# A change to a kernel

A Trainium2 kernel in raw Bass. Each change is traced through the code before it is run; then its result is given, and at the end why.

## The inputs

From the reference program:

~~~python
kernel_name = 'mk_vit_tower_postln_d1_tok_img768_r4_eac02f'
~~~

The reference program's inputs, by name, type and shape:

~~~text
x: float32 [16, 96, 96, 3]
L0_tok_W: float32 [768, 192]
L0_tok_b: float32 [192]
L0_attn_w_qkv: float32 [2304, 192]
L0_attn_w_out: float32 [192, 768]
L0_attn_b_out: float32 [192]
L0_attn_scale: float32 [12]
L0_ffn_Wr: float32 [192, 8]
L0_ffn_br: float32 [8]
L0_ffn_Wgu: float32 [8, 192, 384]
L0_ffn_bgu: float32 [8, 384]
L0_ffn_Wd: float32 [8, 192, 192]
L0_ffn_bd: float32 [8, 192]
~~~

## The kernel

This version passes the check below. Parts that the changes do not touch are left out, as marked.

~~~python
import math
import concourse.bass as bass
from concourse import mybir
from contextlib import ExitStack
D = 192
DA, DB = 128, 64
PD, NC = 768, 6
B, SEQ = 16, 36
T = B * SEQ
TH = T // 2
H, DH = 12, 64
NP = H // 2
# ... lines 13 to 15 left out
IMG = 3
GRP = IMG * SEQ
SIZES = [GRP] * (B // IMG) + [SEQ * (B % IMG)] * (B % IMG > 0)
# ... lines 19 to 24 stand in the diff
ALPHA, LIMIT = 1.702, 7.0
GLU_LIMIT = LIMIT / (1.0 + math.exp(-ALPHA * LIMIT))
MASKED = -2.0 ** 126
C_TOKB, C_BOUT, C_SCALE, C_BR, C_BGU, C_IOTA, C_WR, C_BD = 0, 2, 4, 10, 18, 42, 50, 66
C_SMALL = C_BD + D
TD = 96
# ... lines 31 to 35 left out
def vit_layer(nc, xw_in, w_qkv_a, w_qkv_b, w_out, w_gu_a, w_gu_b, w_down, small, out):
# ... lines 37 to 41 left out
    with ctx:
        def sb(name, shape, dt=f32):
            return ctx.enter_context(nc.sbuf_tensor(name, shape, dt))
# ... lines 45 to 59 left out
        V = reg_x[:, 0:NG * PD].rearrange("p (g n) -> p g n", g=NG)
        reg_q = sb("reg_q", [128, 2 * NP * T])
        qk = reg_q[:, :].rearrange("p (m n) -> p m n", m=2 * NP)
# ... lines 63 to 71 left out
        Pr = reg_p[:, 0:12 * GRP].rearrange("p (k n) -> p k n", k=2)
        PT = reg_p[:, 12 * GRP:24 * GRP].rearrange("p (k n) -> p k n", k=2)
        Pr2 = sb("Pr2", [128, 6 * GRP])
        wout = sb("wout", [128, NP, D])
        sm = sb("sm", [128, C_SMALL])
        hT = sb("hT", [128, 3, T], f32r)
        hb = sb("hb", [128, 2, T])
        rnorm = sb("rnorm", [128, 2, T])
        oT = sb("oT", [128, 2, NP, GRP])
# ... lines 81 to 87 stand in the diff
        zvar = sb("zvar", [128, 2, 3])
        zrstd = sb("zrstd", [128, 2, 3])
        znb = sb("znb", [128, 3])
        ident = sb("ident", [128, 128])
        fold = sb("fold", [128, 128])
        minus_r = sb("minus_r", [128, 128], f32r)
        ident_r = sb("ident_r", [128, 128], f32r)
        onehot = sb("onehot", [128, E * 128], f32r)
# ... lines 96 to 102 stand in the diff
        bup1 = sb("bup1", [128, NT])
        tbo = sb("tbo", [128, 2])
        small_eps = sb("small_eps", [128, 1])
        warm = sb("warm", [128, 1])
        half = sb("half", [128, 1])
        euler = sb("euler", [128, 1])
# ... lines 109 to 115 left out
        lg = sb("lg", [128, 8])
        top = sb("top", [128, 8])
        top_i = sb("top_i", [128, 8], u32)
# ... lines 119 to 125 stand in the diff
        def two(ap):
# ... lines 127 to 132 stand in the diff
        (s_filler, s_fill, s_sel, s_const, s_smprep, s_smhi, s_xhi, s_xlo, s_whi, s_wlod, s_wlop, s_tok, s_hthi, s_htlo, s_hb,
         s_qk, s_sq, s_raw, s_ssq, s_ssk, s_fold, s_root, s_eps0, s_rec0, s_r0, s_nln, s_r, s_v, s_vev, s_qn, s_kn0, s_kn,
         s_s, s_mx, s_sub, s_e, s_sum, s_rinv, s_p, s_pt, s_ptev, s_pv, s_oev, s_op,
         s_st, s_mv, s_ve, s_rstd, s_h1, s_ht, s_h1hi, s_h1lo, s_lgm, s_lg, s_top, s_gap, s_ti, s_idx, s_egap,
         s_rs, s_p1, s_far, s_p2, s_w2, s_wt, s_w2hi, s_w2lo,
         s_gm, s_um, s_bm, s_glu, s_u, s_b, s_act, s_ahi, s_alo, s_alod, s_dn, s_z, s_zd, s_zt, s_zs,
         s_zst, s_zmv, s_zve, s_zrstd, s_znb, s_res) = [
            sem(n) for n in (
                "s_filler s_fill s_sel s_const s_smprep s_smhi s_xhi s_xlo s_whi s_wlod s_wlop s_tok s_hthi s_htlo s_hb "
                "s_qk s_sq s_raw s_ssq s_ssk s_fold s_root s_eps0 s_rec0 s_r0 s_nln s_r s_v s_vev s_qn s_kn0 s_kn "
                "s_s s_mx s_sub s_e s_sum s_rinv s_p s_pt s_ptev s_pv s_oev s_op "
                "s_st s_mv s_ve s_rstd s_h1 s_ht s_h1hi s_h1lo s_lgm s_lg s_top s_gap s_ti s_idx s_egap "
                "s_rs s_p1 s_far s_p2 s_w2 s_wt s_w2hi s_w2lo "
# ... lines 146 to 173 left out
        uses = [("qk", m) for m in range(10)] + [("sum", 0), ("qk", 10), ("qk", 11), ("v", 0), ("v", 1), ("sum", 1)]
        uses += [("v", g) for g in range(2, NG)]
        slot = {use: 2 * (n % 4) for n, use in enumerate(uses)}
        def slot_read(use):
# ... lines 178 to 180 left out
            kind, j = uses[n - 4]
# ... lines 182 to 195 stand in the diff
        def e_bank(n):
# ... lines 197 to 201 left out
        def _(sp):
            for c in range(NC):
                sp.dma_start(xs[:, c], xw_in[c]).then_inc(s_x[c], 16)
                if c == 0:
                    sp.dma_start(sm[:, :], small).then_inc(s_small, 16)
            for k in range(len(pieces)):
# ... lines 208 to 211 left out
                if k == 5:
                    sp.dma_start(wout[:, :, :], w_out).then_inc(s_wo, 16)
            for j in range(6):
                sp.wait_ge(s_res, j + 1)
                sp.dma_start(out[TD * j:TD * j + TD, :], res[0:TD, j, :]).then_inc(s_out, 16)
# ... lines 217 to 225 stand in the diff
                pool.wait_ge(s_sel, n)
                nc.gpsimd.affine_select(out=ap, in_=ap, compare_op=ALU.not_equal, fill=value, base=base,
                                        pattern=pattern, channel_multiplier=1).then_inc(s_sel, 1)
            nc.gpsimd.affine_select(out=ident[:, :], in_=ident[:, :], compare_op=ALU.not_equal, fill=1.0, base=0,
# ... lines 230 to 233 left out
            for i in range(2):
                fill(mask_lf.rearrange("p (a n) -> p a n", a=IMG), -64 * i, [[-1, IMG], [0, SEQ]], 1.0, 3 + 2 * i)
                fill(mask_rf.rearrange("p (h a n) -> p h a n", h=HB, a=IMG), -64 * i, [[0, HB], [-1, IMG], [0, SEQ]],
# ... lines 237 to 240 left out
            def w_lo(k):
# ... lines 242 to 244 left out
                if k in P_WD:
# ... lines 246 to 249 left out
                    nc.gpsimd.tensor_tensor(wd[:, c:c + 4, 192:256], raw[:, :, DA:D], f(wd[:, c:c + 4, 128:192]),
                                            ALU.subtract).then_inc(s_wlop, 1)
                else:
                    dst = piece_dst(k)
                    if k >= 8:
                        pool.wait_ge(s_v, NG)
# ... lines 256 to 265 left out
            def k_norm(g):
                n, o = SIZES[g], OFFS[g]
                kk = qk[:, NP:2 * NP, o:o + n]
# ... lines 269 to 271 left out
                nc.gpsimd.tensor_tensor(kk, kk, rnorm[:, 1:2, o:o + n].to_broadcast([128, NP, n]),
                                        ALU.mult).then_inc(s_kn, 1)
            def probs(u):
                n = SIZES[u // 2]
# ... lines 276 to 279 left out
            def root(g, n, ve, done):
# ... lines 281 to 287 stand in the diff
                pool.wait_ge(s_zve, a + 1)
                nc.gpsimd.tensor_tensor(zrstd[0:TD, a, :], zvar[0:TD, a, :], half[0:TD, :].to_broadcast([TD, 3]),
                                        ALU.pow).then_inc(s_zrstd, 1)
            def act_lo(n):
                pool.wait_ge(s_ahi, n + 1)
                nc.gpsimd.tensor_tensor(acts[:, n % NACT, 1], act_f[:, n % 4], f(acts[:, n % NACT, 0]),
                                        ALU.subtract).then_inc(s_alo, 1)
            pool.wait_ge(s_qn, 1)
            w_lo(6)
            pool.wait_ge(s_kn0, 1)
# ... lines 298 to 326 stand in the diff
                    z_root(0)
            z_root(1)
        @block.scalar
        def _(act):
            def x_hi(c):
                act.wait_ge(s_x[c], 16)
                nc.scalar.activation(xw[:, c, 0, :], xs[:, c, :], ACT.Copy).then_inc(s_xhi, 1)
            def w_hi(k):
                act.wait_ge(*arrival(k))
                raw = raw_piece(k)
                if k in P_WD:
                    c = 4 * P_WD.index(k)
                    dst = wd[:, c:c + 4, 0:D]
                    raw = raw.rearrange("p (c n) -> p c n", c=4)
                else:
                    dst = piece_dst(k)[:, 0, :]
                    if k >= 8:
                        act.wait_ge(s_v, NG)
                nc.scalar.activation(dst, raw, ACT.Copy).then_inc(s_whi, 1)
            act.wait_ge(s_small, 16)
            nc.scalar.activation(small_hi[:, :], sm[:, C_WR:C_SMALL], ACT.Copy).then_inc(s_smhi, 1)
# ... lines 348 to 351 left out
            for t in range(2):
                act.wait_ge(s_tok, t + 1)
                nc.scalar.activation(two(hT[:, t]), halves(4 + 2 * t), ACT.Identity,
                                     bias=sm[:, C_TOKB + t:C_TOKB + t + 1]).then_inc(s_hthi, 1)
# ... lines 356 to 362 left out
            def square(m):
                act.wait_ge(s_qk, m + 1)
                if 4 <= m % NP:
                    act.wait_ge(s_ssk if m >= NP else s_ssq, m % NP - 3)
# ... lines 367 to 369 left out
                nc.scalar.activation(two(dst), halves(slot["qk", m]), ACT.Square).then_inc(s_sq, 1)
            def root(t):
                act.wait_ge(s_fold, t + 1)
                nc.scalar.activation(two(rnorm[:, t]), halves(slot["sum", t]), ACT.Sqrt).then_inc(s_root, 1)
            def first_root(t):
                act.wait_ge(s_rec0, t + 1)
                nc.scalar.activation(rnorm[:, t, 0:GRP], rnorm[:, t, 0:GRP], ACT.Sqrt).then_inc(s_r0, 1)
# ... lines 377 to 380 left out
            def norm_exp(t):
                act.wait_ge(s_nln, t + 1)
                nc.scalar.activation(rnorm[:, t, GRP:T], rnorm[:, t, GRP:T], ACT.Exp, scale=-0.5).then_inc(s_r, 1)
            def v_evac(g):
# ... lines 385 to 388 left out
                nc.scalar.activation(V[0:n, g].rearrange("p (a n) -> p a n", a=2),
                                     ps[0:n, slot["v", g]:slot["v", g] + 2, 0:PD // 2], ACT.Copy).then_inc(s_vev, 1)
# ... lines 391 to 395 left out
            nc.scalar.activation(warm[:, :], sm[:, C_SCALE:C_SCALE + 1], ACT.Sqrt)
            act.wait_ge(s_const, 1)
            root(0)
# ... lines 399 to 403 left out
            root(1)
# ... lines 405 to 410 left out
            def exps(u):
                n = SIZES[u // 2]
# ... lines 413 to 416 left out
                nc.scalar.activation(probabilities(u)[0:n, 0:6 * n].rearrange("p (b n) -> p b n", b=2),
                                     ps[0:n, b:b + 2, 0:HB * n], ACT.Exp).then_inc(s_e, 1)
            def pt_evac(u):
                n = SIZES[u // 2]
                act.wait_ge(s_pt, u + 1)
                if u >= 2:
                    act.wait_ge(s_pv, u - 1)
                nc.scalar.activation(PT[0:n, u % 2, 0:6 * n].rearrange("p (b n) -> p b n", b=2),
                                     ps[0:n, 4:6, 0:HB * n], ACT.Copy).then_inc(s_ptev, 1)
            def o_evac(u):
# ... lines 427 to 445 stand in the diff
                    act.wait_ge(s_w2, 2 * g)
                nc.scalar.activation(rt[0:n, 0:2], top_i[0:n, 0:2], ACT.Copy).then_inc(s_idx, 1)
                act.wait_ge(s_idx, g + 1)
                for j in range(2):
                    nc.scalar.activation(far[0:n, j, :], iota, ACT.Abs, bias=rt[0:n, j:j + 1], scale=-1.0)\
                        .then_inc(s_far, 1)
                act.wait_ge(s_p1, g + 1)
# ... lines 453 to 468 stand in the diff
                act.wait_ge(s_gm, n + 1)
                if n >= 4:
                    act.wait_ge(s_act, n - 3)
                nc.scalar.activation(glu[:, n % 4], ps[:, e_bank(n), 0:TH], ACT.Gelu_apprx_sigmoid,
                                     bias=sm[:, cg:cg + 1]).then_inc(s_glu, 1)
            def act_hi(n):
                act.wait_ge(s_act, n + 1)
                if n >= NACT:
                    act.wait_ge(s_dn, n - NACT + 1)
                nc.scalar.activation(acts[:, n % NACT, 0], act_f[:, n % 4], ACT.Copy).then_inc(s_ahi, 1)
# ... lines 479 to 483 left out
            def z_copy(a):
# ... lines 485 to 487 left out
                nc.scalar.activation(zT[:, 0], ps[:, ACC, 0:TH], ACT.Copy).then_inc(s_z, 1)
            def z_evac():
                act.wait_ge(s_zt, 1)
                nc.scalar.activation(zs[0:TD, 0:2, :], ps[0:TD, z_bank(0), 0:2 * D].rearrange("p (i n) -> p i n", i=2),
                                     ACT.Copy).then_inc(s_zs, 1)
# ... lines 493 to 507 stand in the diff
                if k >= 6:
# ... lines 509 to 551 stand in the diff
                    z_evac()
# ... lines 553 to 557 left out
        def _(dve):
# ... lines 559 to 569 left out
            nc.vector.reciprocal(inv_scale[:, :], sm[:, C_SCALE:C_SCALE + NP]).then_inc(s_smprep, 1)
            nc.vector.tensor_scalar_add(bup1[:, :], sm[:, C_BGU:C_BGU + 2 * NT].rearrange(
                "p (s u k) -> p s u k", s=NPAIR, u=2)[:, :, 1], 1.0).then_inc(s_smprep, 1)
            nc.vector.tensor_tensor(tbo[:, :], sm[:, C_TOKB:C_TOKB + 2], sm[:, C_BOUT:C_BOUT + 2],
                                    ALU.add).then_inc(s_smprep, 1)
            dve.wait_ge(s_smhi, 1)
            nc.vector.tensor_tensor(small_lo[:, :], sm[:, C_WR:C_SMALL], f(small_hi[:, :]),
# ... lines 577 to 583 left out
            nc.vector.scalar_tensor_tensor(out=two(hT[:, 2]), in0=halves(4), scalar=sm[:, C_TOKB:C_TOKB + 1],
                                           in1=two(f(hT[:, 0])), op0=ALU.add, op1=ALU.subtract).then_inc(s_htlo, 1)
            dve.wait_ge(s_hthi, 2)
            nc.vector.scalar_tensor_tensor(out=two(hT[up, 1]), in0=ps[up, 6:8, 0:TH],
                                           scalar=sm[up, C_TOKB + 1:C_TOKB + 2], in1=two(f(hT[up, 1])),
# ... lines 589 to 594 left out
            nc.vector.tensor_copy(mask_r[:, :], mask_rf).then_inc(s_const, 1)
            def raw(m):
                dve.wait_ge(s_sq, m + 1)
                if m < NP:
                    nc.vector.tensor_scalar(two(qk[:, m]), halves(slot["qk", m]), inv_scale[:, m:m + 1], None,
                                            ALU.mult).then_inc(s_raw, 1)
                else:
                    nc.vector.tensor_copy(two(qk[:, m]), halves(slot["qk", m])).then_inc(s_raw, 1)
# ... lines 603 to 609 left out
            def first_norm(t):
                dve.wait_ge(s_root, t + 1)
                nc.vector.tensor_scalar_add(rnorm[:, t, 0:GRP], rnorm[:, t, 0:GRP], NORM_EPS).then_inc(s_eps0, 1)
                dve.wait_ge(s_eps0, t + 1)
                nc.vector.reciprocal(rnorm[:, t, 0:GRP], rnorm[:, t, 0:GRP]).then_inc(s_rec0, 1)
            def q_norm(g):
                n, o = SIZES[g], OFFS[g]
                qq = qk[:, 0:NP, o:o + n]
                if g == 0:
                    dve.wait_ge(s_r0, 1)
                    dve.wait_ge(s_raw, NP)
# ... lines 621 to 638 left out
            for m in range(1, 12):
                raw(m)
                if m < NP:
# ... lines 642 to 650 left out
            def row_max(u):
                n = SIZES[u // 2]
# ... lines 653 to 656 left out
                nc.vector.reduce_max(mx_r[0:n, u % 2, :].rearrange("p (b h) -> p b h", b=2),
                                     ps[0:n, b:b + 2, 0:HB * n].rearrange("p b (h j) -> p b h j", h=HB),
                                     X).then_inc(s_mx, 1)
            def sum_recip(u):
                n = SIZES[u // 2]
# ... lines 662 to 669 left out
            def statistics(g, src, st_done, mv_done, ve_done):
# ... lines 671 to 673 left out
                nc.vector.bn_aggr(mv[0:n, :], stats[0:n, :]).then_inc(mv_done, 1)
# ... lines 675 to 687 stand in the diff
                nc.vector.tensor_scalar(h1[0:n, g % 2, 0:D], ps[0:n, L_BANK, 0:D], mv[0:n, 0:1], rstd[0:n, 0:1],
                                        ALU.subtract, ALU.mult).then_inc(s_h1, 1)
# ... lines 690 to 708 stand in the diff
                if g >= 1:
                    dve.wait_ge(s_w2, 2 * g)
                nc.vector.tensor_scalar(rt[0:n, 2:3], top[0:n, 1:2], top[0:n, 0:1], None, ALU.subtract)\
# ... lines 712 to 727 stand in the diff
                dve.wait_ge(s_um, n + 1)
                if n >= 4:
                    dve.wait_ge(s_act, n - 3)
                nc.vector.tensor_scalar(upw[:, n % 4], ps[:, e_bank(n) + 1, 0:TH], bup1[:, c:c + 1], LIMIT + 1,
                                        ALU.add, ALU.min).then_inc(s_u, 1)
# ... lines 733 to 737 left out
            def expert_in(n):
                up_in(n)
# ... lines 740 to 748 left out
            def act_lo(n):
                dve.wait_ge(s_ahi, n + 1)
                nc.vector.tensor_tensor(acts[:, n % NACT, 1], act_f[:, n % 4], f(acts[:, n % NACT, 0]),
                                        ALU.subtract).then_inc(s_alod, 1)
# ... lines 753 to 757 left out
            def z_tile(a, i):
                if a == 0:
                    return zs[0:TD, i, :]
                return ps[0:TD, z_bank(1) + i // 2, D * (i % 2):D * (i % 2) + D]
# ... lines 762 to 778 left out
            row_max(0)
# ... lines 780 to 850 stand in the diff
                    expert_act(n - 1)
                if n < NT + 4:
                    up_in(n)
                    weigh(n - 1)
# ... lines 855 to 862 stand in the diff
                    ln2_stats(0, n - NT - 6)
# ... lines 864 to 869 left out
            act_lo(2 * NT - 2)
            act_lo(2 * NT - 1)
# ... lines 872 to 877 left out
        def _(pe):
# ... lines 879 to 885 stand in the diff
            for t in range(2):
# ... lines 887 to 889 left out
            for c in range(1, NC):
                hi, lo = xw[:, c, 0], xw[:, c, 1]
                pe.wait_ge(s_xhi, c)
                for t in range(2):
                    for wx, px in ((hi, hi), (hi, lo), (lo, hi)):
                        if t == 0 and wx is hi and px is lo:
                            pe.wait_ge(s_xlo, c)
                        for a in range(2):
                            last = mm(ps[:, 4 + 2 * t + a, 0:TH], wx[:, T + 128 * t:T + 128 * t + 128],
                                      px[:, TH * a:TH * a + TH], start=False,
                                      stop=(c == NC - 1 and wx is lo))
                    if c == NC - 1:
                        last.then_inc(s_tok, 1)
            def wide(bank, w_a, w_b, x, a):
                cols = slice(TH * a, TH * a + TH)
                out_ap = ps[:, bank, 0:TH]
                mm(out_ap, w_a(0), x[:, 0, cols], start=True, stop=False)
                mm(out_ap, w_a(1), x[:, 0, cols], start=False, stop=False)
                mm(out_ap, w_a(0), x[:, 2, cols], start=False, stop=False)
                mm(out_ap, w_b(0), x[:, 1, cols], start=False, stop=False)
                return mm(out_ap, w_b(1), x[:, 1, cols], start=False, stop=True)
            def first_qk():
# ... lines 912 to 924 left out
                for k in range(2):
                    for a in range(2):
                        last = mm(ps[:, a, 0:TH], wb[:, k, 0:128], hT[:, 1, TH * a:TH * a + TH], start=False,
                                  stop=(k == 1))
                last.then_inc(s_qk, 1)
            def qk_unit(m):
# ... lines 931 to 936 left out
                if slot_read(("qk", m)):
                    pe.wait_ge(*slot_read(("qk", m)))
                for a in range(2):
                    last = wide(slot["qk", m] + a, lambda k: wqkv[:, s, 0, k, cols],
                                lambda k: wqkv[:, s, 1, k, cols], hT, a)
                last.then_inc(s_qk, 1)
            def norm_sum(t):
# ... lines 944 to 946 left out
                for a in range(2):
                    last = mm(ps[:, slot["sum", t] + a, 0:TH], fold[:, :], ss[:, t, TH * a:TH * a + TH],
                              start=True, stop=True)
                last.then_inc(s_fold, 1)
            def v_proj(g):
# ... lines 952 to 956 left out
                for a in range(2):
                    cols = slice(PD // 2 * a, PD // 2 * (a + 1))
                    out_ap = ps[0:n, slot["v", g] + a, 0:PD // 2]
# ... lines 960 to 963 left out
                    last = mm(out_ap, hT[:, 1, tok], wqkv[:, 2, 1, 1, cols], start=False, stop=True)
                last.then_inc(s_v, 1)
# ... lines 966 to 977 left out
            def scores(u):
# ... lines 979 to 997 left out
                for m in range(3):
                    for i in range(2):
                        r = slice(64 * i, 64 * i + 64)
                        last = mm(ps[0:n, b + i, m * n:(m + 1) * n], qk[r, 3 * j + m, o:o + n],
                                  qk[r, NP + 3 * j + m, o:o + n], start=False, stop=False, skip_group_check=True)
                last.then_inc(s_s, 1)
            def subtract_max(u):
                n = SIZES[u // 2]
                b = s_bank(u)
                pe.wait_ge(s_mx, u + 1)
                for i in range(2):
                    last = mm(ps[0:n, b + i, 0:HB * n], minus_r[0:n, 0:n],
                              mx_r[0:n, u % 2, HB * i:HB * i + HB].unsqueeze(2).to_broadcast([n, HB, n]),
                              start=False, stop=True, skip_group_check=True)
                last.then_inc(s_sub, 1)
            def p_transpose(u):
                n = SIZES[u // 2]
                if u == 0:
                    pe.wait_ge(s_vev, NG - 1)
                else:
                    pe.wait_ge(s_ptev, u)
                pe.wait_ge(s_p, u + 1)
                for i in range(2):
                    for m in range(3):
                        last = nc.tensor.transpose(ps[0:n, 4 + i, m * n:(m + 1) * n],
                                                   probabilities(u)[0:n, (3 * i + m) * n:(3 * i + m + 1) * n], ident[0:n, 0:n])
                last.then_inc(s_pt, 1)
            def weighted(u):
                g, j = divmod(u, 2)
                n = SIZES[g]
                pe.wait_ge(s_ptev, u + 1)
                if u == 0:
# ... lines 1030 to 1039 stand in the diff
                        last = mm(ps[64 * i:64 * i + 64, O_BANK, m * n:(m + 1) * n], V[0:n, g, c:c + 64],
# ... lines 1041 to 1097 stand in the diff
                b = e_bank(n)
                if n == 0:
# ... lines 1100 to 1106 stand in the diff
                if place(n) - 2 == Z0_AT:
                    pe.wait_ge(s_zs, 2)
                for u in range(2):
                    if back:
                        pe.wait_ge((s_glu, s_u)[u], back[0] + 1)
                    part = slice(384 * u + 128 * k, 384 * u + 128 * k + 128)
                    last = wide(b + u, lambda j: wgu[:, gu_place(s), 0, j, part],
                                lambda j: wgu[:, gu_place(s), 1, j, part], h1T, a)
                    last.then_inc((s_gm, s_um)[u], 1)
            def spread(n):
                a, c = divmod(n, NT)
# ... lines 1118 to 1129 stand in the diff
            def expert(n):
                gate_up(n)
                spread(n)
# ... lines 1133 to 1141 stand in the diff
                mm(ps[:, ACC, 0:TH], ident_r[:, :], h1T[:, 0, cols], start=True, stop=False, skip_group_check=True)
                mm(ps[:, ACC, 0:TH], ident_r[:, :], h1T[:, 2, cols], start=False, stop=False, skip_group_check=True)
                mm(ps[:, ACC + 1, 0:TH], ident_r[:, :], h1T[:, 1, cols], start=True, stop=False, skip_group_check=True)
                for part in (bd_hi, bd_lo):
                    mm(ps[:, ACC, 0:TH], part[:, 0:DA], w2T[:, cols], start=False, stop=False, skip_group_check=True)
                    mm(ps[0:64, ACC + 1, 0:TH], part[:, DA:D], w2T[:, cols], start=False, stop=False,
# ... lines 1148 to 1161 left out
            def z_tiles(a):
# ... lines 1163 to 1171 left out
                for i in range(3):
                    o = D * (i % 2)
                    tok = slice(TD * i, TD * i + TD)
                    nc.tensor.transpose(ps[0:TD, b + i // 2, o:o + DA], zT[:, 0, tok], ident[:, :])
                    last = mm(ps[0:TD, b + i // 2, o + DA:o + D], zT[:, 1, tok], fold[:, 0:DB], start=True, stop=True)
                last.then_inc(s_zt, 1)
            scores(0)
            v_proj(4)
            for k in range(0, NU):
                subtract_max(k)
                if k + 1 < NU:
# ... lines 1183 to 1185 left out
                if k >= 3:
# ... lines 1187 to 1239 stand in the diff
            down(6)
            for n in range(10, 2 * NT):
                if n == NT + 4:
                    residual(1)
                    spread(n - 1)
# ... lines 1245 to 1252 stand in the diff
                    down(n - 4)
# ... lines 1254 to 1256 left out
def kernel(x, L0_tok_W, L0_tok_b, L0_attn_w_qkv, L0_attn_w_out, L0_attn_b_out, L0_attn_scale, L0_ffn_Wr, L0_ffn_br,
# ... lines 1258 to 1265 left out
    w_tok = arr(L0_tok_W).reshape(NC, 128, D)
    xw = np.concatenate([xT, w_tok, w_tok[:, :, DA:]], axis=2)
    wqkvT = arr(L0_attn_w_qkv).T.reshape(D, 3, PD).transpose(1, 0, 2)
    w_outT = arr(L0_attn_w_out).T.reshape(NC, 128, D).transpose(1, 0, 2)
    def tiles(a):
# ... lines 1271 to 1273 left out
        rest = a[..., DA:].transpose(0, 1, 3, 2, 4).reshape(lead, NPAIR, 2, 2 * DB)
        return np.concatenate([full, rest], axis=3).reshape(lead, NPAIR, 6 * 128)
    w_gu = tiles(arr(L0_ffn_Wgu).transpose(1, 0, 2).reshape(D, E * 2 * FI)).transpose(1, 0, 2)
    b_gu = tiles(arr(L0_ffn_bgu).reshape(1, E * 2 * FI)).reshape(NPAIR * 6, 128).T
    wd = arr(L0_ffn_Wd).reshape(NPAIR, 2, FI, D)
    wd = np.concatenate([wd[:, :, :DA].reshape(NPAIR, 2 * DA, D), wd[:, :, DA:].reshape(NPAIR, 2 * DB, D)], axis=1)
    wd = wd.reshape(3, 4, 128, D).transpose(0, 2, 1, 3).reshape(3, 128, 4 * D)
    small = np.zeros((128, C_SMALL), np.float32)
    for col, vec in ((C_TOKB, arr(L0_tok_b)), (C_BOUT, arr(L0_attn_b_out))):
        small[:, col] = vec[:DA]
        small[:DB, col + 1] = small[DB:, col + 1] = vec[DA:]
    small[:, C_SCALE:C_SCALE + NP] = np.repeat(arr(L0_attn_scale).reshape(NP, 2).T, DH, axis=0)
    small[:, C_BR:C_BR + E] = arr(L0_ffn_br)
# ... lines 1287 to 1298 left out
        aps.append(nc.dram_tensor(name, a.shape, mybir.dt.float32, kind="ExternalInput").ap())
# ... lines 1300 to 1303 left out
~~~

## The check

Each version is built for the chip and then run in the instruction-level simulator with its race detector on. The run must end, and the outputs must be finite and agree with the reference within bounds. A version can fail by a data race, a semaphore race, a deadlock, NaN or inf, wrong values, a read of memory that it has not written, or a refusal by the build. The simulator fills memory that was never written with NaN and refuses most reads of bytes that still belong to an earlier tile.

## Change 1, to the kernel above

~~~diff
--- before.py
+++ after.py
@@ -19,6 +19,10 @@
 OFFS = [GRP * g for g in range(len(SIZES))]
 NG = len(SIZES)
 NU = 2 * NG
+TSIZES = [GRP, GRP, GRP, 124, 128]
+TOFFS = [0, GRP, 2 * GRP, 3 * GRP, 3 * GRP + 124]
+NTT = len(TSIZES)
+LATE = 3
 BANK = 512
 HB = 3
 LN_EPS, NORM_EPS = 1e-5, 1e-8
@@ -81,7 +85,9 @@
         onehot_f = oT[:, :, :, :].rearrange("p a m n -> p (a m n)")[:, 0:E * 128]
         mask_lf = rnorm[:, 0, 0:GRP]
         mask_rf = rnorm[:, 1, 0:HB * GRP]
-        h1 = sb("h1", [128, 2, D + DB])
+        reg_h = sb("reg_h", [128, 2 * (D + DB)])
+        h1 = reg_h[:, :].rearrange("p (a n) -> p a n", a=2)
+        filler = reg_h[:, 0:BANK // 2].bitcast(bf16)
         w2T = sb("w2T", [128, T], f32r)
         zstats = sb("zstats", [128, 3, 6])
         zmv = sb("zmv", [128, 2, 3, 2])
@@ -96,7 +102,6 @@
         small_hi = sb("small_hi", [128, 16 + D], f32r)
         small_lo = sb("small_lo", [128, 16 + D], f32r)
         bd_hi, bd_lo = small_hi[:, 16:16 + D], small_lo[:, 16:16 + D]
-        filler = sb("filler", [128, BANK], bf16)
         mask_l = sb("mask_l", [128, GRP], bf16)
         mask_r = sb("mask_r", [128, HB * GRP], bf16)
         inv_scale = sb("inv_scale", [128, NP])
@@ -119,7 +124,7 @@
         rt = sb("rt", [128, 8])
         far = sb("far", [128, 2, 8])
         p2 = sb("p2", [128, 2])
-        w2 = sb("w2", [128, 128])
+        w2 = sb("w2", [128, 3, 128])
         ps = ctx.enter_context(nc.psum_tensor("ps", [128, 8, BANK], f32))
         def halves(bank):
             return ps[:, bank:bank + 2, 0:TH]
@@ -127,6 +132,17 @@
             return ap.rearrange("p (a n) -> p a n", a=2)
         def probabilities(u):
             return (Pr[:, 0], Pr[:, 1], Pr2)[u % 3]
+        def o_tiles(g):
+            if g < LATE:
+                return oT[:, g % 2, :, 0:SIZES[g]]
+            o = OFFS[g] - OFFS[LATE]
+            return qk[:, NP:2 * NP, o:o + SIZES[g]]
+        def o_stationary(i, m):
+            if i < LATE:
+                return oT[:, i % 2, m, 0:TSIZES[i]]
+            o = TOFFS[i] - TOFFS[LATE]
+            return qk[:, NP + m, o:o + TSIZES[i]]
+        W_BATCH = [(0, 1, 2), (3, 4)]
         s_x = [sem(f"s_x{i}") for i in range(NC)]
         s_piece = [sem(f"s_piece{i}") for i in range(17)]
         (s_small, s_wo, s_out) = [sem(n) for n in ("s_small", "s_wo", "s_out")]
@@ -182,14 +198,14 @@
             return {"qk": s_raw, "sum": s_root, "v": s_vev}[kind], j + 1
         def s_bank(u):
             return 2 * (u % 2)
-        O_BANK, W_COL = 6, HB * GRP
-        L_BANK, HT_COL, LG_COL = 7, 0, W_COL + GRP
+        O_BANK = 6
+        L_BANK, HT_COL, LG_COL = 7, 0, 500
         ACC = 4
         B_BANK = O_BANK
         def ht_bank(g):
             return O_BANK if g < 4 else L_BANK
-        def wt_bank(g):
-            return O_BANK if g == 2 else L_BANK
+        def wt_bank(b):
+            return (O_BANK, L_BANK)[b]
         def place(n):
             return n if n < Z0_AT else n + 1
         Z0_AT = NT + 4
@@ -217,9 +233,9 @@
             sp.wait_ge(s_out, 16 * 6)
         @block.gpsimd
         def _(pool):
-            nc.gpsimd.memset(filler[:, :], 0.0).then_inc(s_filler, 1)
+            nc.gpsimd.memset(filler, 0.0).then_inc(s_filler, 1)
             for t, value in ((ident[:, :], 0.0), (fold[:, :], 0.0), (onehot_f, 0.0), (mask_lf, 0.0),
-                             (half[:, :], -0.5), (euler[:, :], math.e), (w2[:, :], 0.0), (mask_rf, MASKED)):
+                             (half[:, :], -0.5), (euler[:, :], math.e), (w2[:, :, :], 0.0), (mask_rf, MASKED)):
                 nc.gpsimd.memset(t, value).then_inc(s_fill, 1)
             pool.wait_ge(s_fill, 8)
             def fill(ap, base, pattern, value, n):
@@ -281,7 +297,7 @@
                 pool.wait_ge(ve, g + 1)
                 nc.gpsimd.tensor_tensor(rstd[0:n, :], var_e[0:n, :], half[0:n, :], ALU.pow).then_inc(done, 1)
             def gap_exp(g):
-                n = SIZES[g]
+                n = TSIZES[g]
                 pool.wait_ge(s_gap, g + 1)
                 nc.gpsimd.tensor_tensor(rt[0:n, 3:4], euler[0:n, :], rt[0:n, 2:3], ALU.pow).then_inc(s_egap, 1)
             def z_root(a):
@@ -298,29 +314,29 @@
             w_lo(7)
             k_norm(1)
             for k in range(0, NU):
-                if k >= 5 and k % 2 == 1:
-                    root(k // 2 - 2, SIZES[k // 2 - 2], s_ve, s_rstd)
+                if k >= 6 and k % 2 == 0:
+                    root(k // 2 - 3, TSIZES[k // 2 - 3], s_ve, s_rstd)
                 probs(k)
                 if k in (0, 2, 4, 6):
                     k_norm(2 + k // 2)
-                if k >= 7 and k % 2 == 1:
-                    gap_exp(k // 2 - 3)
+                if k >= 8 and k % 2 == 0:
+                    gap_exp(k // 2 - 4)
                 if k in (1, 3, 5):
                     w_lo(8 + k // 2)
                 if k >= 7:
                     w_lo(k + 4)
+            gap_exp(2)
+            root(3, TSIZES[3], s_ve, s_rstd)
             w_lo(16)
-            root(4, SIZES[4], s_ve, s_rstd)
-            gap_exp(3)
-            root(5, SIZES[5], s_ve, s_rstd)
+            root(4, TSIZES[4], s_ve, s_rstd)
             act_lo(0)
             act_lo(1)
             act_lo(2)
             act_lo(3)
+            gap_exp(3)
+            act_lo(4)
             gap_exp(4)
-            act_lo(4)
             act_lo(5)
-            gap_exp(5)
             for n in range(6, LAST_LO):
                 act_lo(n)
                 if n == NT + 8:
@@ -427,19 +443,19 @@
                 g, j = divmod(u, 2)
                 n = SIZES[g]
                 act.wait_ge(s_pv, u + 1)
-                if g >= 2:
-                    act.wait_ge(s_op, g - 1)
-                nc.scalar.activation(oT[:, g % 2, 3 * j:3 * j + 3, 0:n],
+                if g == 2:
+                    act.wait_ge(s_op, 1)
+                nc.scalar.activation(o_tiles(g)[:, 3 * j:3 * j + 3, :],
                                      ps[:, O_BANK, 0:HB * n].rearrange("p (m n) -> p m n", m=3), ACT.Copy)\
                     .then_inc(s_oev, 1)
             def h1_evac(g):
-                n, o = SIZES[g], OFFS[g]
+                n, o = TSIZES[g], TOFFS[g]
                 act.wait_ge(s_ht, g + 1)
                 nc.scalar.activation(h1T[:, 0:2, o:o + n],
                                      ps[:, ht_bank(g), HT_COL:HT_COL + 2 * n].rearrange("p (k n) -> p k n", k=2),
                                      ACT.Copy).then_inc(s_h1hi, 1)
             def choose(g):
-                n = SIZES[g]
+                n = TSIZES[g]
                 iota = sm[0:n, C_IOTA:C_IOTA + 8]
                 act.wait_ge(s_ti, g + 1)
                 if g >= 1:
@@ -453,16 +469,17 @@
                 nc.scalar.activation(p2[0:n, :], rt[0:n, 4:6], ACT.Copy, scale=rt[0:n, 3:4]).then_inc(s_p2, 1)
                 act.wait_ge(s_far, 2 * g + 2)
                 act.wait_ge(s_p2, g + 1)
-                if g >= 1:
-                    act.wait_ge(s_wt, g)
+                if g >= 3:
+                    act.wait_ge(s_wt, g - 2)
                 for j, prob in enumerate((rt[0:n, 4:6], p2[0:n, :])):
-                    nc.scalar.activation(w2[0:n, 0:64].rearrange("p (a e) -> p a e", a=2)[:, :, 8 * j:8 * j + 8],
+                    nc.scalar.activation(w2[0:n, g % 3, 0:64].rearrange("p (a e) -> p a e", a=2)[:, :, 8 * j:8 * j + 8],
                                          far[0:n, j:j + 1, :].to_broadcast([n, 2, 8]), ACT.Relu,
                                          bias=prob[:, 0:1], scale=prob[:, 1:2]).then_inc(s_w2, 1)
-            def w2_hi(g):
-                n, o = SIZES[g], OFFS[g]
-                act.wait_ge(s_wt, g + 1)
-                nc.scalar.activation(w2T[:, o:o + n], ps[:, wt_bank(g), W_COL:W_COL + n], ACT.Copy).then_inc(s_w2hi, 1)
+            def w2_hi(b):
+                first, last = W_BATCH[b][0], W_BATCH[b][-1]
+                o, n = TOFFS[first], TOFFS[last] + TSIZES[last] - TOFFS[first]
+                act.wait_ge(s_wt, last + 1)
+                nc.scalar.activation(w2T[:, o:o + n], ps[:, wt_bank(b), 0:n], ACT.Copy).then_inc(s_w2hi, 1)
             def expert(n):
                 c = n % NT
                 cg = C_BGU + 6 * (c // 3) + c % 3
@@ -493,15 +510,13 @@
                 nc.scalar.activation(zs[0:TD, 2, :], ps[0:TD, z_bank(0) + 1, 0:D], ACT.Copy).then_inc(s_zs, 1)
             for k in range(0, NU):
                 exps(k)
-                if k in (9, 11):
-                    w2_hi(k // 2 - 4)
                 if k >= 3:
                     o_evac(k - 3)
                 if k >= 2:
                     pt_evac(k - 2)
-                if k >= 6 and k % 2 == 0:
+                if k >= 7 and k % 2 == 1:
                     h1_evac(k // 2 - 3)
-                if k >= 8 and k % 2 == 0:
+                if k >= 9 and k % 2 == 1:
                     choose(k // 2 - 4)
                 if k in (0, 2, 4):
                     w_hi(8 + k // 2)
@@ -509,43 +524,38 @@
                     w_hi(k + 5)
             o_evac(9)
             pt_evac(10)
-            h1_evac(3)
+            o_evac(10)
+            pt_evac(11)
             choose(2)
             expert(0)
-            o_evac(10)
-            pt_evac(11)
+            o_evac(11)
             expert(1)
-            o_evac(11)
+            h1_evac(3)
+            w2_hi(0)
+            expert(2)
+            expert(3)
+            act_hi(0)
+            act_hi(1)
             h1_evac(4)
-            expert(2)
-            w2_hi(2)
-            choose(3)
-            act_hi(0)
-            expert(3)
-            act_hi(1)
-            h1_evac(5)
             act_hi(2)
             expert(4)
             act_hi(3)
             expert(5)
+            choose(3)
             act_hi(4)
             expert(6)
+            choose(4)
             act_hi(5)
-            w2_hi(3)
-            choose(4)
             expert(7)
             act_hi(6)
+            w2_hi(1)
             expert(8)
             act_hi(7)
-            w2_hi(4)
-            choose(5)
             for n in range(9, 2 * NT):
                 expert(n)
                 if n == NT + 4:
                     act_hi(n - 1)
                 act_hi(n if n >= NT + 4 else n - 1)
-                if n == 10:
-                    w2_hi(5)
                 if n == NT + 2:
                     z_copy(0)
                 if n == NT + 3:
@@ -675,13 +685,13 @@
                 dve.wait_ge(mv_done, g + 1)
                 nc.vector.tensor_scalar_add(var_e[0:n, :], mv[0:n, 1:2], LN_EPS).then_inc(ve_done, 1)
             def ln1_stats(g):
-                n = SIZES[g]
+                n = TSIZES[g]
                 dve.wait_ge(s_op, g + 1)
                 if g >= 1:
                     dve.wait_ge(s_h1, 2 * g)
                 statistics(g, ps[0:n, L_BANK, 0:D], s_st, s_mv, s_ve)
             def ln1(g):
-                n = SIZES[g]
+                n = TSIZES[g]
                 dve.wait_ge(s_rstd, g + 1)
                 if g >= 2:
                     dve.wait_ge(s_ht, g - 1)
@@ -690,19 +700,19 @@
                 nc.vector.tensor_scalar(h1[0:n, g % 2, D:D + DB], ps[0:n, L_BANK, DA:D], mv[0:n, 0:1], rstd[0:n, 0:1],
                                         ALU.subtract, ALU.mult).then_inc(s_h1, 1)
             def h1_lo(g):
-                n, o = SIZES[g], OFFS[g]
+                n, o = TSIZES[g], TOFFS[g]
                 dve.wait_ge(s_h1hi, g + 1)
                 nc.vector.tensor_tensor(h1T[:, 2, o:o + n], ps[:, ht_bank(g), HT_COL:HT_COL + n], f(h1T[:, 0, o:o + n]),
                                         ALU.subtract).then_inc(s_h1lo, 1)
                 nc.vector.tensor_tensor(h1T[up, 1, o:o + n], ps[up, ht_bank(g), HT_COL + n:HT_COL + 2 * n],
                                         f(h1T[up, 1, o:o + n]), ALU.subtract).then_inc(s_h1lo, 1)
             def read_logits(g):
-                n = SIZES[g]
+                n = TSIZES[g]
                 dve.wait_ge(s_lgm, g + 1)
-                nc.vector.tensor_tensor(lg[0:n, :], ps[0:n, ht_bank(g), LG_COL:LG_COL + 8], sm[0:n, C_BR:C_BR + 8],
+                nc.vector.tensor_tensor(lg[0:n, :], ps[0:n, O_BANK if g < LATE else L_BANK, LG_COL:LG_COL + 8], sm[0:n, C_BR:C_BR + 8],
                                         ALU.add).then_inc(s_lg, 1)
             def rank(g):
-                n = SIZES[g]
+                n = TSIZES[g]
                 dve.wait_ge(s_lg, g + 1)
                 nc.vector.max(top[0:n, :], lg[0:n, :]).then_inc(s_top, 1)
                 dve.wait_ge(s_top, g + 1)
@@ -712,16 +722,17 @@
                     .then_inc(s_gap, 1)
                 nc.vector.max_index(top_i[0:n, :], top[0:n, :], lg[0:n, :]).then_inc(s_ti, 1)
             def router_weights(g):
-                n = SIZES[g]
+                n = TSIZES[g]
                 dve.wait_ge(s_egap, g + 1)
                 nc.vector.tensor_scalar(rt[0:n, 6:7], rt[0:n, 3:4], 1.0, None, ALU.add).then_inc(s_rs, 1)
                 nc.vector.tensor_scalar(rt[0:n, 7:8], rt[0:n, 3:4], -1.0, -1.0, ALU.mult, ALU.add).then_inc(s_rs, 1)
                 dve.wait_ge(s_rs, 2 * g + 2)
                 nc.vector.reciprocal(rt[0:n, 4:6], rt[0:n, 6:8]).then_inc(s_p1, 1)
-            def w2_lo(g):
-                n, o = SIZES[g], OFFS[g]
-                dve.wait_ge(s_w2hi, g + 1)
-                nc.vector.tensor_tensor(w2T[32:48, o:o + n], ps[32:48, wt_bank(g), W_COL:W_COL + n],
+            def w2_lo(b):
+                first, last = W_BATCH[b][0], W_BATCH[b][-1]
+                o, n = TOFFS[first], TOFFS[last] + TSIZES[last] - TOFFS[first]
+                dve.wait_ge(s_w2hi, b + 1)
+                nc.vector.tensor_tensor(w2T[32:48, o:o + n], ps[32:48, wt_bank(b), 0:n],
                                         f(w2T[32:48, o:o + n]), ALU.subtract).then_inc(s_w2lo, 1)
             def up_in(n):
                 c = n % NT
@@ -780,71 +791,66 @@
             v_evac(4)
             q_norm(1)
             for k in range(0, NU):
-                if k >= 5 and k % 2 == 1:
-                    ln1_stats(k // 2 - 2)
+                if k >= 6 and k % 2 == 0:
+                    ln1_stats(k // 2 - 3)
                 if k + 1 < NU:
                     row_max(k + 1)
-                if k >= 5 and k % 2 == 1:
-                    ln1(k // 2 - 2)
+                if k >= 6 and k % 2 == 0:
+                    ln1(k // 2 - 3)
                 if k in (1, 3, 5, 7):
                     q_norm(k // 2 + 2)
                 sum_recip(k)
                 if k == 0:
                     v_evac(5)
-                if k in (9, 11):
-                    w2_lo(k // 2 - 4)
+                if k >= 8 and k % 2 == 0:
+                    read_logits(k // 2 - 4)
+                    rank(k // 2 - 4)
+                if k >= 9 and k % 2 == 1:
+                    router_weights(k // 2 - 4)
                 if k >= 7 and k % 2 == 1:
-                    read_logits(k // 2 - 3)
-                    rank(k // 2 - 3)
-                if k >= 8 and k % 2 == 0:
-                    router_weights(k // 2 - 4)
-                if k >= 6 and k % 2 == 0:
                     h1_lo(k // 2 - 3)
+            read_logits(2)
+            rank(2)
+            ln1_stats(3)
+            ln1(3)
             router_weights(2)
+            up_in(0)
+            up_in(1)
             h1_lo(3)
             ln1_stats(4)
+            w2_lo(0)
+            up_in(2)
             ln1(4)
-            up_in(0)
-            read_logits(3)
-            rank(3)
-            up_in(1)
-            router_weights(3)
-            h1_lo(4)
-            up_in(2)
-            w2_lo(2)
-            ln1_stats(5)
             weigh(0)
             expert_act(0)
-            ln1(5)
             up_in(3)
             weigh(1)
             expert_act(1)
             weigh(2)
             expert_act(2)
-            h1_lo(5)
+            h1_lo(4)
             up_in(4)
             weigh(3)
             expert_act(3)
+            read_logits(3)
+            rank(3)
             read_logits(4)
-            rank(4)
             up_in(5)
             weigh(4)
             expert_act(4)
-            router_weights(4)
-            read_logits(5)
+            router_weights(3)
             up_in(6)
             weigh(5)
             expert_act(5)
-            w2_lo(3)
-            rank(5)
+            rank(4)
+            router_weights(4)
             up_in(7)
             weigh(6)
             expert_act(6)
-            router_weights(5)
+            w2_lo(1)
             up_in(8)
             weigh(7)
             expert_act(7)
-            w2_lo(4)
             for n in range(9, 2 * NT):
                 if n == NT + 4:
                     weigh(n - 1)
@@ -855,8 +861,6 @@
                     expert_act(n - 1)
                 else:
                     expert_in(n)
-                if n == 10:
-                    w2_lo(5)
                 if n == NT + 2:
                     z_tail(0)
                 if NT + 6 <= n < NT + 9:
@@ -879,7 +883,7 @@
             mm = nc.tensor.matmul
             def keep_warm(n):
                 for _ in range(n):
-                    mm(ps[:, 3, :], filler[:, 0:128], filler[:, :], start=True, stop=True)
+                    mm(ps[:, 3, :], filler[:, 0:128], filler, start=True, stop=True)
             pe.wait_ge(s_filler, 1)
             keep_warm(8)
             pe.wait_ge(s_x[0], 16)
@@ -1030,10 +1034,10 @@
                     pe.wait_ge(s_vev, NG)
                 else:
                     pe.wait_ge(s_oev, u)
-                if u >= 4 and u % 2 == 0:
-                    pe.wait_ge(s_h1lo, u - 2)
-                if u >= 5 and u % 2 == 1:
-                    pe.wait_ge(s_lg, (u - 3) // 2)
+                if u in (5, 7, 9):
+                    pe.wait_ge(s_h1lo, u - 3)
+                if u in (6, 8, 10):
+                    pe.wait_ge(s_lg, u // 2 - 2)
                 for m in range(3):
                     for i in range(2):
                         c = 128 * (3 * j + m) + 64 * i
@@ -1041,57 +1045,51 @@
                                   PT[0:n, u % 2, (3 * i + m) * n:(3 * i + m + 1) * n], start=True, stop=True)
                 last.then_inc(s_pv, 1)
             def project(g):
-                n, o = SIZES[g], OFFS[g]
-                pe.wait_ge(s_oev, 2 * g + 2)
+                n, o = TSIZES[g], TOFFS[g]
+                pe.wait_ge(s_oev, (2, 4, 6, 10, 12)[g])
                 if g == 0:
                     pe.wait_ge(s_wo, 16)
                     pe.wait_ge(s_hb, 2)
                 else:
                     pe.wait_ge(s_h1, 2 * g)
-                if g >= 3:
-                    pe.wait_ge(s_w2lo, g - 2)
-                if g == 5:
-                    pe.wait_ge(s_h1lo, 10)
                 tok = slice(o, o + n)
                 for m in range(NP):
-                    mm(ps[0:n, L_BANK, 0:D], oT[:, g % 2, m, 0:n], wout[:, m, :], start=(m == 0), stop=False,
+                    mm(ps[0:n, L_BANK, 0:D], o_stationary(g, m), wout[:, m, :], start=(m == 0), stop=False,
                        skip_group_check=True)
                 mm(ps[0:n, L_BANK, 0:DA], hb[:, 0, tok], ident[:, :], start=False, stop=False, skip_group_check=True)
                 mm(ps[0:n, L_BANK, DA:D], hb[:, 1, tok], ident[:, 0:DB], start=False, stop=True,
                    skip_group_check=True).then_inc(s_op, 1)
             def h1_transpose(g):
-                n = SIZES[g]
-                pe.wait_ge(s_oev, min(2 * g + 4, NU))
+                n = TSIZES[g]
+                pe.wait_ge(s_oev, 2 * g + 5 if g < LATE else NU)
                 pe.wait_ge(s_h1, 2 * g + 2)
                 nc.tensor.transpose(ps[:, ht_bank(g), HT_COL:HT_COL + n], h1[0:n, g % 2, 0:DA], ident[0:n, 0:n])
                 nc.tensor.transpose(ps[:, ht_bank(g), HT_COL + n:HT_COL + 2 * n], h1[0:n, g % 2, DA:D + DB],
                                     ident[0:n, 0:n]).then_inc(s_ht, 1)
             def logits(g):
-                n, o = SIZES[g], OFFS[g]
+                n, o = TSIZES[g], TOFFS[g]
                 tok = slice(o, o + n)
-                pe.wait_ge(s_h1lo, 2 * (g + 1) if g < 4 else 2 * NG)
-                if g < 4:
-                    pe.wait_ge(s_oev, 2 * g + 5)
+                pe.wait_ge(s_h1lo, 2 * (g + 1) if g < LATE else 2 * NTT)
+                if g < LATE:
+                    pe.wait_ge(s_oev, 2 * g + 6)
                 else:
                     pe.wait_ge(s_lg, g)
-                out_ap = ps[0:n, ht_bank(g), LG_COL:LG_COL + 8]
+                bank = O_BANK if g < LATE else L_BANK
+                out_ap = ps[0:n, bank, LG_COL:LG_COL + 8]
                 a_hi, a_lo, b_hi, b_lo = small_hi[:, 0:8], small_lo[:, 0:8], small_hi[:, 8:16], small_lo[:, 8:16]
                 mm(out_ap, h1T[:, 0, tok], a_hi, start=True, stop=False, skip_group_check=True)
                 mm(out_ap, h1T[:, 0, tok], a_lo, start=False, stop=False, skip_group_check=True)
                 mm(out_ap, h1T[:, 2, tok], a_hi, start=False, stop=False, skip_group_check=True)
                 mm(out_ap, h1T[:, 1, tok], b_hi, start=False, stop=False, skip_group_check=True)
                 mm(out_ap, h1T[:, 1, tok], b_lo, start=False, stop=True, skip_group_check=True).then_inc(s_lgm, 1)
-            def w_transpose(g):
-                n = SIZES[g]
-                pe.wait_ge(s_w2, 2 * g + 2)
-                if g < 2:
-                    pe.wait_ge(s_h1, 2 * g + 6)
-                elif g == 2:
-                    pe.wait_ge(s_oev, NU)
-                else:
-                    pe.wait_ge(s_lg, NG)
-                    pe.wait_ge(s_w2lo, g)
-                nc.tensor.transpose(ps[:, wt_bank(g), W_COL:W_COL + n], w2[0:n, :], ident[0:n, 0:n]).then_inc(s_wt, 1)
+            def w_transpose(b):
+                pe.wait_ge(s_h1lo, 8 if b == 0 else 2 * NTT)
+                pe.wait_ge(s_lg, W_BATCH[b][-1] + 1)
+                for g in W_BATCH[b]:
+                    n, c = TSIZES[g], TOFFS[g] - TOFFS[W_BATCH[b][0]]
+                    pe.wait_ge(s_w2, 2 * g + 2)
+                    nc.tensor.transpose(ps[:, wt_bank(b), c:c + n], w2[0:n, g % 3, :], ident[0:n, 0:n])\
+                        .then_inc(s_wt, 1)
             def gate_up(n):
                 a, c = divmod(n, NT)
                 s, k = divmod(c, 3)
@@ -1100,7 +1098,7 @@
                     pe.wait_ge(s_e, NU)
                     pe.wait_ge(s_h1lo, 6)
                 if n == NT:
-                    pe.wait_ge(s_h1lo, 2 * NG)
+                    pe.wait_ge(s_h1lo, 2 * NTT)
                 if a == 0 and k == 0:
                     pe.wait_ge(*lo_done(P_GU[s][1]))
                 back = [q for q in range(2 * NT) if place(q) == place(n) - 2]
@@ -1118,12 +1116,11 @@
                 s, k = divmod(c, 3)
                 if n == 0:
                     pe.wait_ge(s_oev, NU)
-                    pe.wait_ge(s_lg, 4)
-                    pe.wait_ge(s_w2lo, 3)
+                    pe.wait_ge(s_w2lo, 1)
                 else:
                     pe.wait_ge(s_b, n)
                 if n == NT:
-                    pe.wait_ge(s_w2lo, NG)
+                    pe.wait_ge(s_w2lo, 2)
                 first = 256 * s + (0, 128, 64)[k]
                 mm(ps[:, B_BANK, 0:TH], onehot[:, first:first + 128], w2T[:, TH * a:TH * a + TH], start=True, stop=True)\
                     .then_inc(s_bm, 1)
@@ -1133,9 +1130,9 @@
             def residual(a):
                 if a == 0:
                     pe.wait_ge(s_ptev, NU)
-                    pe.wait_ge(s_w2lo, 3)
-                else:
-                    pe.wait_ge(s_w2lo, NG)
+                    pe.wait_ge(s_w2lo, 1)
+                else:
+                    pe.wait_ge(s_w2lo, 2)
                     pe.wait_ge(s_z, 1)
                     pe.wait_ge(s_zd, 1)
                 cols = slice(TH * a, TH * a + TH)
@@ -1187,53 +1184,49 @@
                     weighted(k - 3)
                 if k >= 2:
                     p_transpose(k - 2)
-                if k in (9, 11):
-                    w_transpose(k // 2 - 4)
                 if k >= 7 and k % 2 == 1:
-                    logits(k // 2 - 3)
-                if k >= 6 and k % 2 == 0:
                     h1_transpose(k // 2 - 3)
-                if k >= 4 and k % 2 == 0:
+                if k in (5, 7, 9):
                     project(k // 2 - 2)
+                if k >= 8 and k % 2 == 0:
+                    logits(k // 2 - 4)
             weighted(9)
             p_transpose(10)
+            logits(2)
+            project(3)
+            weighted(10)
+            p_transpose(11)
+            gate_up(0)
+            weighted(11)
+            gate_up(1)
             h1_transpose(3)
             project(4)
-            gate_up(0)
-            weighted(10)
-            p_transpose(11)
-            logits(3)
-            gate_up(1)
-            weighted(11)
-            h1_transpose(4)
+            w_transpose(0)
             gate_up(2)
-            w_transpose(2)
-            project(5)
             spread(0)
             gate_up(3)
             spread(1)
             residual(0)
             spread(2)
-            h1_transpose(5)
+            h1_transpose(4)
             gate_up(4)
             spread(3)
             down(0)
+            logits(3)
             logits(4)
             gate_up(5)
             spread(4)
             down(1)
-            logits(5)
             gate_up(6)
             spread(5)
             down(2)
-            w_transpose(3)
             gate_up(7)
             spread(6)
             down(3)
+            w_transpose(1)
             gate_up(8)
             spread(7)
             down(4)
-            w_transpose(4)
             gate_up(9)
             spread(8)
             down(5)
@@ -1245,8 +1238,6 @@
                     z_tiles(0)
                 gate_up(n)
                 spread(n - 1 if n < NT + 4 else n)
-                if n == 10:
-                    w_transpose(5)
                 if n < NT + 3:
                     down(n - 3)
                 elif n > NT + 3:
~~~

### Trace

1. Hunks, in order.
- Constants: TSIZES [108,108,108,124,128], TOFFS [0,108,216,324,448], NTT=5, LATE=3.
- `reg_h` now holds both `h1` and the bf16 `filler`; the separate `filler` goes. `w2` grows to [128,3,128].
- `o_tiles` and `o_stationary` put attention output of groups 3 to 5 into the k half of `qk`. W_BATCH is added.
- PSUM: LG_COL=500; `wt_bank` gives bank 6 for batch 0 and bank 7 for batch 1, at column 0.
- Pool: memsets, `root` and `gap_exp` positions, TSIZES.
- ACT: `o_evac` wait, `h1_evac`, `choose` (s_wt g-2, slot g%3), batched `w2_hi`, new tail.
- DVE: TSIZES, read bank of the logits, batched `w2_lo`, new loop and tail.
- PE: `keep_warm`, waits in `weighted`, `project`, `h1_transpose`, `logits`, `w_transpose`, `gate_up`, `spread`, `residual`, new order.

2. Shapes. SIZES is five 108s and a 36, so NG=6, NU=12, T=576. TSIZES sums to 324+252=576, and no tile exceeds 128 rows. `reg_h` has 512 fp32 columns; `reg_h[:, 0:256].bitcast(bf16)` gives 512 bf16, the BANK width. SBUF: `w2` adds 1024 bytes per partition and the old `filler` frees 1024, so the space is unchanged.

3. Can `h1` overwrite `filler` while the warm matmuls read it? The printed `keep_warm(8)` is at the head of PE. The first `h1` write is `ln1(0)`, after DVE waited `s_op` 1, raised by a later PE matmul. The Trainium skill's tensor-engine page states that matmuls complete in program order, so the filler reads are over.

4. Late outputs. Group 3 goes to k columns 0:108, group 4 to 108:216, group 5 to 216:252. Those held keys of groups 0, 1 and 2, read by `scores(0)` to `scores(5)`. `o_evac(6)` waits `s_pv` 7, from `weighted(6)` at k=9; all those scores precede it on PE. `first_k` (group 0) and `k_norm` (groups 1 and 2) wrote them earlier still, before the scores. `project(3)` reads columns 0:124, needing u=6..9, and waits `s_oev` 10. `project(4)` reads 124:252 and waits 12. For group 2, slot 0 of `oT` is reused after `s_op` 1. Other views of `reg_q` are in left-out lines; whether an expert buffer lies over the k half cannot be seen. Printed order helps partly: `act_hi(0)` follows `expert(3)`, whose `s_gm` 4 comes after `project(4)`; `expert(0)` does not have this cover.

5. Bank 6 inside the loop. k=7: `weighted(4)`, then `h1_transpose(0)` waits `s_oev` 5, so outputs 0..4 are drained. k=8: `weighted(5)` waits `s_h1lo` 2; `logits(0)` waits `s_oev` 6. k=9: `weighted(6)` waits `s_lg` 1. k=11: `weighted(8)` waits `s_lg` 2, and `h1_transpose(2)` waits `s_oev` 9. `weighted(9)` waits `s_h1lo` 6; `logits(2)` waits `s_oev` 10; `weighted(10)` waits `s_lg` 3. Every reader is covered before the next PE write.

6. Bank 6 at the tail. `h1_transpose(3)` waits `s_oev` 12 and uses columns 0:248. `w_transpose(0)` waits `s_h1lo` 8 and `s_lg` 3, filling 0:324. `spread(0)` waits `s_w2lo` 1. That was the suspicious reuse, and it is ordered.

7. Bank 7. `project(g)` waits `s_h1` 2g, so `ln1(g-1)` has read. `h1_transpose(4)` waits `s_h1` 10. `logits(3)` waits `s_h1lo` 10, `logits(4)` waits `s_lg` 4, `w_transpose(1)` waits `s_h1lo` 10 and `s_lg` 5. Each accumulation group ends before the next `start=True` in the bank, so cleared bits harm nothing.

8. `w2` slots. Groups 0,1,2 use 0,1,2. `choose(3)` reuses slot 0 after `s_wt` 1, `choose(4)` slot 1 after 2. Unwritten columns are zero from the memset of all three. `w2_hi` waits `s_wt` 3 and 5, one increment per transpose. Batch 0 covers tokens 0:324, enough for TH=288; `spread(NT)` and `residual(1)` wait `s_w2lo` 2.

9. Loop progress. `project(0)` at PE k=5 feeds DVE `ln1_stats(0)` at k=6, pool `root(0)` k=6, `ln1(0)`, PE `h1_transpose(0)` k=7, ACT `h1_evac(0)` k=7, DVE `h1_lo(0)` k=7, PE `logits(0)` k=8, DVE `rank(0)` k=8, pool `gap_exp(0)` k=8, DVE `router_weights(0)` and ACT `choose(0)` k=9. Groups 1 and 2 repeat this two trips later.

10. Tail, first part. `choose(2)` needs `router_weights(2)`, which sits behind `ln1(3)`. That needs `project(3)` (`s_oev` 10, from `o_evac(9)` ahead of `choose(2)`) and pool `root(3)` after `gap_exp(2)`. `o_evac(11)` needs `weighted(11)`, after `gate_up(0)`, which needs only `s_e` 12, `s_h1lo` 6 and weights. `w_transpose(0)` needs `s_w2` 6 and `h1_lo(3)`; neither waits for it. `expert(3)` before `act_hi(0)` needs `gate_up(3)`, which needs `s_glu` 2, `s_u` 2 and weights only.

11. Tail, second part. `logits(4)` needs `read_logits(3)`, behind `expert_act(3)`, which needs `spread(3)`, earlier on PE. `choose(3)` needs pool `gap_exp(3)`, after `act_lo(3)`, whose `act_hi(3)` precedes `choose(3)`. `rank(4)` needs `s_w2` 8 from `choose(3)`. `w_transpose(1)` needs `choose(4)`, behind `expert(6)`; `gate_up(6)` is earlier on PE. `w2_hi(1)` follows `act_hi(6)`, whose `weigh(6)` needs `spread(6)`, issued before `w_transpose(1)`. No cycle appears.

12. DVE neighbours: `rank(3)` is now followed at once by `read_logits(4)`. `max_index` reads `lg` and the next instruction overwrites it; only `s_lgm` 5 is waited, and nothing implies `s_ti` 4. Is this a race? It is a write after a read on one strict FIFO engine. The Trainium skill's VectorE page says a next op does not start until the pipe empties, and its warning concerns a read after a write. The page also says ops that are not held start earlier, so some doubt stays. The read is issued first and streams the same eight elements; the values should hold. The read-after-write pairs keep waits on `s_lg` and `s_top`.

13. Rows 108 to 127 are newly used. `ident`, `half`, `euler`, `rt`, `lg` and `w2` have 128 rows; `C_BR` is filled for all rows. The iota fill is left out.

14. Weighing. No certain fault is found. The riskiest new access is the late output in the k half of `qk`; `act.wait_ge(s_pv, u + 1)` closes it against the scores. Remaining doubts are the hidden `reg_q` views and the adjacent `lg` overwrite, which would show as a data race. The forecast is a pass.

Verdict before the run: it passes the check (chance of passing: 73 in 100).

### Result

The version failed with a data race.

~~~text
RaceCondition: Single-core race (core 0)
WRITE(lg) without proper synchronization with prior op READ(lg) which is DVE instruction #162, but this WRITE is only synchronized with DVE instructions through #160.
Prior Instruction I-1110 : DVE MaxIndex out=[dt.uint32@top_i_set:[[8, 124], [1, 8]]] in=[dt.float32@top_set:[[8, 124], [1, 8]], dt.float32@lg_set:[[8, 124], [1, 8]]]  update:S[s_ti]++1
Current Instruction I-1112 : DVE TensorTensor wait:S[s_lgm]>=5 out=[dt.float32@lg_set:[[8, 128], [1, 8]]] in=[dt.float32@ps_set+4084:[[4096, 128], [1, 8]], dt.float32@sm_set+10:[[258, 128], [1, 8]]] op=AluOpType.add  update:S[s_lg]++1
  F
~~~

## Trying a fix

Step 12 found this pair. `MaxIndex` of `rank(3)`, I-1110, is the READ numbered #162; `read_logits(4)`, I-1112, overwrites `lg`, ordered only through #160. A repair needs `s_ti` 4 before that write; waiting in `read_logits` covers every group.

~~~diff
--- before.py
+++ after.py
@@ -710,4 +710,6 @@
                 n = TSIZES[g]
                 dve.wait_ge(s_lgm, g + 1)
+                if g >= 1:
+                    dve.wait_ge(s_ti, g)
                 nc.vector.tensor_tensor(lg[0:n, :], ps[0:n, O_BANK if g < LATE else L_BANK, LG_COL:LG_COL + 8], sm[0:n, C_BR:C_BR + 8],
                                         ALU.add).then_inc(s_lg, 1)
~~~

The new wait orders each `lg` overwrite after the previous `max_index`. `rank(g - 1)` always precedes `read_logits(g)` on DVE and raises `s_ti` to g, so the wait adds no deadlock, and it also covers the next write of `top`. Counts and space are unchanged. The remaining risk is a later race that this one hid, likely in views of `reg_q` on left-out lines; the printed waits on banks 6 and 7 hold, so a pass is expected. Chance of passing: 83 in 100.

The patched version passed the check.

The pass confirms that `s_ti` g before each `lg` write closes the race and adds no deadlock; that the result holds on a chip is not shown, since the patched version was not run on one. The wait is on MaxIndex's own increment, so it cures the fault and keeps the reorder. It gives up any overlap of `read_logits(4)` with that read. The forecast's hidden race in `reg_q` views, a guess at left-out lines, did not appear.

## Why change 1 failed

The message supplies the deciding rule: program order on DVE does not order a write after an earlier read; a wait or an explicit drain must cover that read. Before the change, `router_weights(3)` and `h1_lo(5)` stood between and carried such waits.

Harm on a chip is unclear: the Trainium skill's VectorE page says an op that is not held starts before the previous one drains, and the stale reads that it reports are of reads after writes.

The trace in hindsight. Step 12 named the exact pair, then closed it with "The read is issued first and streams the same eight elements; the values should hold", taking issue order for completion order. It also leaned on the pipe emptying, although it noted itself that ops that are not held start earlier. Step 14 then kept the overwrite as a doubt, although step 12 had found that nothing implies `s_ti` 4, and the check needs such a wait.

The old order would have shown the loss. `router_weights(3)` stood between `rank(3)` and `read_logits(4)`, and its `dve.wait_ge(s_rs, 2 * g + 2)` waits on DVE instructions later than the MaxIndex. `h1_lo(5)` also waited on ACT work queued behind `choose(3)`, which waits for `s_ti` 4. Between `rank(4)` and `read_logits(5)`, `router_weights(4)` did the same as `router_weights(3)`.

Step 9's "Groups 1 and 2 repeat this two trips later" is loose: `logits(2)`, `read_logits(2)`, `rank(2)` and `choose(2)` run after the loop.

To carry over. When a reorder changes what stands between a write of a shared buffer and an earlier reader on the same VectorE queue, look for a wait that covers that reader's completion. List the waits inside each call that used to stand between them, since one of those may have been the only protection.
